# Eight transformer layers, alternating attention and feed-forward, over 512-token sequences

A Trainium2 kernel in raw Bass, and a series of changes to it. Each change is traced through the code, then its result is given.

The kernel takes batches of 512 tokens through up to eight layers, `attn0` to `ffn3`, each written as a generator that issues operations and yields. Two streams, each with 22 SBUF tiles `o.T` (seen as float32r through `o.R`) and four PSUM banks `o.P`, are interleaved by `Queues.merge`, which models start times and keeps the order of each stream on each engine. Every operation names the operations that it waits for; `number` and `emit` turn these into waits on one counting semaphore per engine, and each DMA has a semaphore of its own. `x` holds tokens on partitions; `norm` makes a feature-major copy by TensorE transposes, and the results are added back into `x`. Tile and bank reuse is ordered only by these named waits and by the order of each engine's queue, with `o.f` holding, for each bank, the operation that its next use waits for.

## The inputs

The reference program's inputs, by name, type and shape:

~~~text
L0_attn_hidden_states: float32 [8, 512, 128]
L0_attn_Wq: float32 [128, 128]
L0_attn_Wk: float32 [128, 128]
L0_attn_Wv: float32 [128, 128]
L0_attn_Wo: float32 [128, 128]
L0_ffn_Wv: float32 [128, 128]
L0_ffn_bv: float32 [128]
L0_ffn_Wg: float32 [8, 128]
L0_ffn_bg: float32 [8]
L0_ffn_Wp: float32 [8, 8, 128]
L0_ffn_alpha: float32 []
L0_ffn_g_r: float32 [8]
L0_ffn_b_r: float32 [8]
L0_ffn_g_c: float32 [8]
L0_ffn_b_c: float32 [8]
L0_ffn_W1: float32 [8, 32, 128]
L0_ffn_b1: float32 [8, 32]
L0_ffn_W2: float32 [8, 128, 32]
L0_ffn_b2: float32 [8, 128]
L1_attn_Wq: float32 [128, 128]
L1_attn_Wk: float32 [128, 128]
L1_attn_Wv: float32 [128, 128]
L1_attn_Wo: float32 [128, 128]
L1_attn_bo: float32 [128]
L1_attn_Wf: float32 [8, 64]
L1_attn_bf: float32 [64]
L1_ffn_router_w: float32 [16, 128]
L1_ffn_gate_up_proj: float32 [16, 128, 256]
L1_ffn_down_proj: float32 [16, 128, 128]
L1_ffn_shared_gate_w: float32 [512, 128]
L1_ffn_shared_up_w: float32 [512, 128]
L1_ffn_shared_down_w: float32 [128, 512]
L2_attn_WQ: float32 [128, 128]
L2_attn_WK: float32 [128, 128]
L2_attn_WV: float32 [128, 128]
L2_ffn_expert_sel: float32 [32, 128]
L2_ffn_keys: float32 [32, 128, 64]
L2_ffn_values: float32 [32, 64, 128]
L3_attn_norm1_w: float32 [128]
L3_attn_norm2_w: float32 [128]
L3_attn_dw_kernel: float32 [128, 1, 4]
L3_attn_dw_bias: float32 [128]
L3_attn_pw_w: float32 [128, 128]
L3_attn_pw_b: float32 [128]
L3_attn_x_proj_w: float32 [104, 8]
L3_attn_dt_proj_w: float32 [8, 8]
L3_attn_dt_proj_b: float32 [8]
L3_attn_A_log: float32 [16, 48]
L3_attn_out_proj_w: float32 [128, 128]
L3_attn_out_proj_b: float32 [128]
L3_attn_gate_w: float32 [256, 128]
L3_attn_up_w: float32 [256, 128]
L3_attn_down_w: float32 [128, 256]
L3_ffn_W_fc: float32 [512, 128]
L3_ffn_W_proj: float32 [128, 512]
~~~

## The kernel

This version passes the check below. Parts that the changes do not touch are left out, as marked.

~~~python
import numpy as np
import concourse.bass as bass
from concourse import mybir
from contextlib import ExitStack
NL = 8
D, T, NT = 128, 512, 4
BIGNEG = -1.7014118346046923e38
class Op:
    def __init__(self, eng, fn, waits, cost):
        self.eng, self.fn, self.waits, self.cost = eng, fn, waits, cost
        self.used, self.n, self.sem, self.end = False, 0, None, None
class Queues:
    NAMES = ("tensor", "vector", "scalar", "gpsimd", "sync")
    AFTER = dict(tensor=158, vector=92, scalar=116, gpsimd=26, sync=60)
    BEFORE = dict(tensor=72, vector=37, scalar=37, gpsimd=63, sync=70)
    def __init__(self):
        self.q = {e: [] for e in self.NAMES}
        self.free = {e: 0.0 for e in self.NAMES}
        self.into = None
    def put(self, eng, fn, *waits, sem=None, cost=100.0):
        flat = []
        for w in waits:
            flat += [w] if isinstance(w, Op) else [x for x in (w or []) if x is not None]
        for w in flat:
            w.used = True
        op = Op(eng, fn, flat, cost)
        op.sem = sem
        if self.into is None:
            self.place(op)
        else:
            self.into[eng].append(op)
        return op
    def start(self, op):
        t = self.free[op.eng]
        for w in op.waits:
            if w.end is None:
                return None
            t = max(t, w.end + self.BEFORE[op.eng])
        return t
    def place(self, op):
        t = self.start(op)
        self.free[op.eng] = t + (50.0 if op.sem is not None else op.cost)
        op.end = t + op.cost + self.AFTER[op.eng]
        self.q[op.eng].append(op)
    def merge(self, programs, ahead=120):
        held = [{e: [] for e in self.NAMES} for _ in programs]
        alive = [True] * len(programs)
        while True:
            for i, g in enumerate(programs):
                while alive[i] and sum(map(len, held[i].values())) < ahead:
                    self.into = held[i]
                    alive[i] = next(g, self) is not self
                    self.into = None
            best = None
            for i, h in enumerate(held):
                for e, ops in h.items():
                    if ops:
                        t = self.start(ops[0])
                        if t is None:
                            continue
                        key = (t // 200, ops[0].cost)
                        if best is None or key < best[0]:
                            best = (key, i, e)
            if best is None:
                break
            self.place(held[best[1]][best[2]].pop(0))
        assert not any(ops for h in held for ops in h.values())
    def number(self):
        for ops in self.q.values():
            n = 0
            for op in ops:
                if op.used and op.sem is None:
                    n += 1
                    op.n = n
    def emit(self, eng, name, sems):
        seen = {}
        for op in self.q[name]:
            need = {}
            for w in op.waits:
                key = w.sem if w.sem is not None else sems[w.eng]
                val = 16 if w.sem is not None else w.n
                if need.get(key.num, (None, 0))[1] < val:
                    need[key.num] = (key, val)
            for k, (s, val) in need.items():
# ... lines 85 to 92 left out
def program(nc, x_d, w_d, out_d, cols, groups):
    f32, bf16, f32r = mybir.dt.float32, mybir.dt.bfloat16, mybir.dt.float32r
    ALU, ACT, AX = mybir.AluOpType, mybir.ActivationFunctionType, mybir.AxisListType.X
    NB = x_d.shape[1] // T
    W = w_d.shape[1]
    Q = Queues()
    ctx = ExitStack()
    with ctx:
        def sb(name, shape, dt=f32):
            return ctx.enter_context(nc.sbuf_tensor(name, shape, dt))
        def sem(name):
            return ctx.enter_context(nc.semaphore(name))
# ... lines 105 to 110 left out
        def wv(name):
            a, b = cols[name]
            return wt[:, a:b]
        def width(ap):
            n = 1
            for z in ap.shape[1:]:
                n *= z
            return n
        def pe(fn, *w, cost):
            return Q.put("tensor", fn, *w, cost=cost)
        def dve(fn, *w, n=512):
            return Q.put("vector", fn, *w, cost=62 + 1.05 * n)
        def act(fn, *w, n=512, ptr=0):
            return Q.put("scalar", fn, *w, cost=52 + 0.833 * n + 93 * ptr)
        def pool(fn, *w, cost):
            return Q.put("gpsimd", fn, *w, cost=cost)
        def mm(out, l, r, start, stop, *w, loose=False):
            n = width(r)
            c = max(214, 1.676 * n) if r.dtype == f32 else max(56, 0.421 * n)
            return pe(lambda e: e.matmul(out, l, r, start=start, stop=stop, skip_group_check=loose), *w, cost=c)
        def tr(out, i, *w):
            n = i.shape[0]
            return pe(lambda e: e.transpose(out, i, wv("ident")[0:n, 0:n]), *w, cost=n * 0.86)
        def tt(out, a, b, op, *w):
            return dve(lambda e: e.tensor_tensor(out, a, b, op), *w, n=width(out))
        def ptt(out, a, b, op, *w):
            n = width(out)
            return pool(lambda e: e.tensor_tensor(out, a, b, op), *w, cost=160 * n + 300 if op == POW else 170 + 2.06 * n)
        def ts(out, a, s1, op0, s2, op1, *w):
            n = width(out) // 2 + 58 * sum(not isinstance(z, (int, float, type(None))) for z in (s1, s2))
            if op1 is None:
                return dve(lambda e: e.tensor_scalar(out, a, s1, None, op0), *w, n=n)
            return dve(lambda e: e.tensor_scalar(out, a, s1, s2, op0, op1), *w, n=n)
        def cp(out, a, *w):
            return dve(lambda e: e.tensor_copy(out, a), *w, n=width(out))
        def stt(out, a, s, b, op0, op1, *w):
            return dve(lambda e: e.scalar_tensor_tensor(out, a, s, b, op0, op1), *w, n=width(out))
        def red(out, a, op, *w, neg=None):
            return dve(lambda e: e.tensor_reduce(out, a, AX, op, negate=neg), *w, n=width(a))
        def rcp(out, a, *w):
            return dve(lambda e: e.reciprocal(out, a), *w, n=8 * width(out))
        def ac(out, a, f, *w, **kw):
            ptr = sum(not isinstance(z, (int, float)) for z in kw.values())
            return act(lambda e: e.activation(out, a, f, **kw), *w, n=width(out), ptr=ptr)
        MUL, ADD, SUB, MAX, LT, POW = ALU.mult, ALU.add, ALU.subtract, ALU.max, ALU.is_lt, ALU.pow
        COPY, IDN, EXP, TANH, SQR, RELU, LN, ABS = (ACT.Copy, ACT.Identity, ACT.Exp, ACT.Tanh, ACT.Square,
# ... lines 157 to 162 left out
        def load_x(b, *w):
            dst = xt[b % 3]
            return Q.put("sync", lambda e: e.dma_start(dst[:, :], x_d[:, b * T:(b + 1) * T]), *w, sem=s_x[b], cost=2500)
# ... lines 166 to 184 left out
        C = {}
        def bf3(dst1, dst2, dst3, src, r1, r2, *w):
            d = cp(dst1, src, *w)
            d = tt(r1, src, dst1, SUB, d)
            d = cp(dst2, r1, d)
            d = tt(r2, r1, dst2, SUB, d)
            return cp(dst3, r2, d)
        def select(dst, n, i):
            v = dst.rearrange("p (e f) -> p e f", f=i)
            b = lambda k: wv("ident")[:, k * n:k * n + n].unsqueeze(2).to_broadcast([128, n, i])
            d = tt(v, b(0), b(1), ADD, t_w[0])
            return tt(v, v, b(2), ADD, d)
        def consts(o, layer):
            if layer in C:
                return
            C[layer] = True
            if layer == "attn0":
                C["id"] = cp(identb[:, :], wv("ident"), t_w[0])
                C["mq"] = cp(mqb[:, :], wv("mneg"))
                z = pool(lambda e: e.memset(sst[:, :].bitcast(f32), 0.0), cost=450)
                C["sst"] = cp(sst[:, :].rearrange("p (g k c) -> p g k c", g=4, k=4)[:, :, 0:4:2, :],
                              wv("ident").rearrange("p (g c) -> p g c", g=4).unsqueeze(2).to_broadcast([128, 4, 2, 32]),
                              z, t_w[0])
            if layer == "ffn0":
                C["b1"] = ts(half_b1[:, :], wv("b1"), 0.5, MUL, None, None, t_w[1])
                a0 = ac(gb2[:, 0:1], wv("alpha"), EXP, t_w[1], scale=-1.0)
                a1 = ts(gb2[:, 1:2], gb2[:, 0:1], 1.0, ADD, None, None, a0)
                a2 = rcp(gb2[:, 2:3], gb2[:, 1:2], a1)
                ts(wv("gc"), wv("gc"), gb2[:, 2:3], MUL, None, None, a2)
                C["gb"] = ts(wv("bc"), wv("bc"), gb2[:, 2:3], MUL, None, None, a2)
                C["sel8"] = select(sel8[:, :], 8, 32)
            if layer == "attn1":
                lo, hi, raw = o.T[9][:, 0:256], o.T[9][:, 256:512], wv("a1f")
                d = cp(wfs[:, :], raw, t_w[2])
                d = tt(lo, raw, wfs[:, :].bitcast(f32), SUB, d)
                d = ts(hi, wfs[:, :].bitcast(f32), wv("hl")[:, 0:1], MUL, None, None, d)
                C["wfs"] = stt(wfs[:, :], lo, wv("hl")[:, 1:2], hi, MUL, ADD, d)
            if layer == "ffn1":
                for k in range(8):
                    c = slice(512 * k, 512 * k + 512)
                    raw, tmp = wv("f1gu")[:, c], o.R[13 + k % 4]
                    a = ac(tmp, raw, COPY, t_w[3], C["gu", k - 4] if k > 3 else None)
                    d = tt(gu_lo[:, c], raw, tmp.bitcast(f32), SUB, a)
                    C["gu", k] = ac(gu_hi[:, c], tmp.bitcast(f32), COPY, d)
            if layer == "ffn2":
                C["sel32"] = select(sel32[:, :], 32, 64)
            if layer == "attn3":
                for d_ in range(8):
                    C["rep"] = cp(repr_[:, 128 * d_:128 * d_ + 128].rearrange("p (h j) -> p h j", j=8),
                                  wv("ident").rearrange("p (h j) -> p h j", j=8)[:, :, d_:d_ + 1].to_broadcast([128, 16, 8]))
                m = mm(o.P[3][:, 0:128], wv("dtx"), wv("dtp"), True, True, t_w[6], o.f[3])
                o.f[3] = C["wdt"] = cp(wdt[:, :], o.P[3][:, 0:128], m)
                c0 = ac(negA[:, :], wv("Alog"), EXP, t_w[6])
                C["A"] = ts(negA[:, :], negA[:, :], -1.0, MUL, None, None, c0)
        class S:
            pass
        NTILE = 22
        def stream(s):
            o = S()
            o.P = [ctx.enter_context(nc.psum_tensor(f"P{s}{i}", [128, 512], f32)) for i in range(4)]
            base = -(-nc.sbuf_base // 32) * 32
            o.M = sb(f"M{s}", [128, NTILE * T])
            o.MR = nc.alloc_sbuf_tensor_at(f"MR{s}", [128, NTILE * T], f32r, offset=base)
            o.T = [o.M[:, i * T:(i + 1) * T] for i in range(NTILE)]
# ... lines 249 to 254 left out
        def tiles(o, a, b):
            return o.M[:, a * T:b * T]
        def bcol(ap):
            return ap.to_broadcast([128, 128])
        def v3(ap, a):
            return ap.rearrange("p (a b) -> p a b", a=a)
        def outs(o, b, h, w, first, last, *wait):
            for j in range(4):
                c = slice(128 * j, 128 * j + 128)
                m = mm(o.P[b][:, c], h[:, c], w, first and j == 0, last, *wait, o.f[b] if first else None, loose=True)
            return m
        def moments(o, rows, m):
            st = o.st
            s = [dve(lambda e, j=j: e.bn_stats(st[:, 6 * j:6 * j + 6], rows[:, 128 * j:128 * j + 128]), m, n=128)
                 for j in range(4)]
            for j in range(4):
                d = dve(lambda e, j=j: e.bn_aggr(st[:, 24 + 2 * j:26 + 2 * j], st[:, 6 * j:6 * j + 6]), s[j], n=8)
            mv = st[:, 24:32].rearrange("p (j c) -> p j c", c=2)
            return d, mv[:, :, 0], mv[:, :, 1]
        def to_features(o, xtok, b, dst, *w, scale=None):
            for j in range(4):
                m = tr(o.P[b][:, 128 * j:128 * j + 128], xtok[:, 128 * j:128 * j + 128], w[j if len(w) == 4 else 0], o.f[b])
            if scale is None:
                o.f[b] = a = ac(dst, o.P[b][:, :], COPY, m)
            else:
                o.f[b] = a = ac(dst, o.P[b][:, :], COPY, m, scale=scale)
            return a
        XT = NTILE - 1
        def norm(o, x, t_in, dst, xk=None):
            xk, st = o.T[XT] if xk is None else xk, o.st
            d, _, var = moments(o, x, t_in)
            d = ts(st[:, 32:36], var, 1e-5, ADD, None, None, d)
            o.rs = p = ptt(st[:, 36:40], st[:, 32:36], wv("mhalf")[:, 0:4], POW, d)
            d = []
            for j in range(4):
                c = slice(128 * j, 128 * j + 128)
                d.append(ts(xk[:, c], x[:, c], st[:, 24 + 2 * j:25 + 2 * j], SUB, st[:, 36 + j:37 + j], MUL, p))
            o.tt = d[3]
            if dst is not None:
                o.t = to_features(o, xk, 1, dst, *d)
            yield
        def rms(o, rows, t_in, dst, gain, of_norm=False):
            st, y = o.st, o.T[XT - 1]
            if of_norm:
# ... lines 299 to 313 left out
        def topk_left(o, vals, k, mx, rep, fill, t_in):
            for j in range(4):
                m = dve(lambda e, j=j: e.max(mx[:, j, :], vals[:, j, :]), t_in, n=40)
            m = dve(lambda e: e.memset(mx[:, :, k:8], -3.0e38), m, n=32)
            for j in range(4):
                r = dve(lambda e, j=j: e.match_replace(rep[:, j, :], mx[:, j, :], vals[:, j, :], fill), m, n=40)
            return m, r
# ... lines 321 to 338 left out
        def parts(o, w, xn, b, hi, lo, scale, *wait):
            P, f = o.P, o.f
            m = mm(P[b][:, :], wv(w), xn[:, :], True, True, o.t, f[b], *wait)
            a = ac(hi[:, :], P[b][:, :], COPY, m, scale=scale)
            f[b] = d = stt(lo[:, :], P[b][:, :], scale, hi.bitcast(f32), MUL, SUB, a)
            return d
        def stack(o, hi, lo, g, b, dst, t_hl, *wait):
            P, f = o.P, o.f
            mm(P[b][0:96, :], sst[:, 128 * g:128 * g + 96], hi[:, :], True, False, t_hl, f[b], C["sst"])
            m = mm(P[b][0:96, :], sst[:, 128 * g + 32:128 * g + 128], lo[:, :], False, True)
            f[b] = a = ac(dst[0:96, :], P[b][0:96, :], COPY, m, *wait)
            return a, m
        def attn0(o, x, t_in):
# ... lines 352 to 366 left out
            def stack_q(g):
                tqs[g], mq[0] = stack(o, kst[1], qst[3], g, 2 + g % 2, qst[g], thl)
            def spread_k(g):
                args = (v3(kst[g % 2][0:96, :], 4),
                        ks.bitcast(f32)[0:96, 128 * g:128 * g + 128].unsqueeze(1).to_broadcast([96, 4, 128]),
                        wv("hms")[0:96, :].unsqueeze(2).to_broadcast([96, 4, 128]), MUL, tks_,
                        used[g - 2] if g > 1 else mq[0] if g else None)
                tks[g] = ptt(*args) if g else tt(*args)
# ... lines 375 to 391 left out
            def weigh(n):
                g, w = n // 4, n % 4
                b = n % 2
                r = red(negm[:, w, 4 * g:4 * g + 4], v3(P[b][:, :], 4), MAX, tm[n], neg=True)
                for h in range(4):
                    f[b] = ac(pq[b][:, 128 * h:128 * h + 128], P[b][:, 128 * h:128 * h + 128], EXP, r,
                              te[n - 2] if n > 1 else None, bias=negm[:, w, 4 * g + h:4 * g + h + 1])
# ... lines 399 to 443 left out
        def silu_times(g, other, th, s, dst, t_g, t_oth, *fr):
            a = ac(th, g, TANH, t_g, *fr, scale=0.5)
            d = stt(s, th, 1.0, g, ADD, MUL, a)
            return d, stt(dst, s, 0.5, other, MUL, MUL, d, t_oth)
        def gates_to_rows(o, g, n, gp, r1, r2, b, dst, z, t_in):
            gv = gp.rearrange("p (j c) -> p j c", j=4)
            d = bf3(gv[:, :, 0:n], gv[:, :, n:2 * n], gv[:, :, 2 * n:3 * n], g, r1, r2, z, t_in)
            for j in range(4):
                m = mm(o.P[b][:, 128 * j:128 * j + 128], gv[:, j, :], identb[:, :], True, True, d, o.f[b])
            o.f[b] = a = ac(dst, o.P[b][:, :], COPY, m)
            return a
        def bfw(tile, i=0):
            return tile[:, 256 * i:256 * i + 256].bitcast(bf16)
# ... lines 457 to 468 left out
            def hidden(c):
                m = mm(P[3][:, :], wv("f0w1")[:, 128 * c:128 * c + 128], VT[:, :], True, True, f[3], tv)
                a0 = ac(hb[:, :], P[3][:, :], IDN, m, ts1[0], bias=wv("b1")[:, c:c + 1])
                f[3] = ta[c] = ac(th[:, :], P[3][:, :], TANH, a0, C["b1"], scale=0.5, bias=half_b1[:, c:c + 1])
            def swish(c):
                ts1[c] = stt(s1[c][:, :], th[:, :], 1.0, hb[:, :], ADD, MUL, ta[c])
# ... lines 475 to 539 left out
        def attn1(o, x, t_in):
# ... lines 541 to 546 left out
            R_ = o.R[10:17]
# ... lines 548 to 553 left out
            def bank():
                nonlocal turn
                turn ^= 1
                return turn
# ... lines 558 to 576 left out
            for u in range(8):
                g, i = u // 2, u % 2
                if u < 7:
                    features(u + 1)
                if i == 1 and g < 2:
                    tks[g + 2], ml = stack(o, R_[0], R_[5], g + 2, bank(), kst[g % 2], thl, mk[g])
                for j in range(2):
                    for c in (2 * g, 2 * g + 1):
                        h = c // 4
                        done[u] = mm(P[2 + h][:, 72 * (c % 4):72 * (c % 4) + 72],
                                     kf[i][:, 256 * j + 128 * (c % 2):256 * j + 128 * (c % 2) + 128],
                                     va[:, 2 * i + j, 8 * h:8 * h + 8, :].rearrange("p h c -> p (h c)"),
                                     i == 0 and j == 0 and c % 4 == 0, i == 1 and j == 1, tkf[u], tv, f[2 + h], loose=True)
                if u == 5:
                    tq = parts(o, "a1q", xn, bank(), R_[6], R_[5], 1.0, ml, to)
                if u >= 6:
                    tqs[u - 6], _ = stack(o, R_[6], R_[5], u - 6, bank(), qst[u - 6], tq, to)
                if u == 3:
                    f[2] = tkv0 = tt(kvm[:, 0:4, :], v3(P[2][:, 0:288], 4), v3(wv("kvmask"), 4), MUL, done[u])
                yield
            f[3] = tkv1 = tt(kvm[:, 4:8, :], v3(P[3][:, 0:288], 4), v3(wv("kvmask"), 4), MUL, done[7])
            used = [None, None]
            last = [None, None]
            ta = [None] * 8
            mq = [None] * 4
            def qfeat(c):
                b, g = bank(), c // 2
                mq[g] = m = mm(P[b][:, :], wfs[0:98, 128 * (c % 2):128 * (c % 2) + 128], qst[g % 2][0:98, :], True, True,
                               tqs[g], to, f[b])
                f[b] = ta[c] = ac(qf[c % 2][:, :], P[b][:, :], RELU, m, used[c % 2])
            qfeat(0)
            yield
            for c in range(8):
                if c < 7:
                    qfeat(c + 1)
                if c % 2 == 0 and 2 <= c < 6:
                    tqs[c // 2 + 1], _ = stack(o, R_[6], R_[5], c // 2 + 1, bank(), qst[(c // 2 + 1) % 2], tq, mq[c // 2 - 1])
                g = c // 4
                used[c % 2] = last[g] = mm(P[2 + g][0:72, :], kvm[:, c, :], qf[c % 2][:, :], c % 4 == 0, c % 4 == 3,
                                           ta[c], tkv1 if g else tkv0, f[2 + g])
                yield
            m = heads_out(o, wv("a1o"), oA, oB, qf[0], qf[1], 1e-6, last)
            f[3] = o.t = tt(x, x, P[3][:, :], ADD, m, tbo)
            yield
        def ffn1(o, x, t_in):
            P, f, Tt, sm = o.P, o.f, o.T, o.sm
            xn, xk, xh, xl = Tt[0], Tt[XT], o.R[11], o.R[12]
            th, s1, t1, tm = [Tt[2], Tt[3]], [Tt[4], Tt[5]], [Tt[6], Tt[7]], [Tt[8], Tt[9]]
            mp, mT = bfw(Tt[10], 0), bfw(Tt[10], 1)
            z = pool(lambda e: e.memset(mp.bitcast(f32), 0.0), t_in, cost=300)
            yield from norm(o, x, t_in, xn[:, :])
            tx = o.t
            for j in range(4):
                m = mm(P[1][:, 16 * j:16 * j + 16], xn[:, 128 * j:128 * j + 128], wv("f1r"), True, True, tx, f[1], t_w[3])
            f[1] = d = cp(sm[:, 8:72], P[1][:, 0:64], m)
            lg = sm[:, 8:72].rearrange("p (j e) -> p j e", j=4)
# ... lines 633 to 653 left out
            def expert(b, c):
                mm(P[b][:, :], gu_hi[:, c:c + 128], xl[:, :], True, False, f[b], txs, C["gu", c // 512])
                mm(P[b][:, :], gu_lo[:, c:c + 128], xh[:, :], False, False)
                return mm(P[b][:, :], gu_hi[:, c:c + 128], xh[:, :], False, True)
            def up(u):
                i = u % 2
                if u < 4:
                    mg = mm(P[2][:, :], wv("f1sg")[:, 128 * u:128 * u + 128], xn[:, :], True, True, f[2])
                    mu = mm(P[3][:, :], wv("f1su")[:, 128 * u:128 * u + 128], xn[:, :], True, True, f[3])
                    f[2], f[3] = silu_times(P[2][:, :], P[3][:, :], th[i][:, :], s1[i][:, :], tm[i][:, :], mg, mu, um[i])
                    tready[i] = f[3]
                else:
                    e = u - 4
                    mg, mu = expert(2, 256 * e), expert(3, 256 * e + 128)
                    mk = mm(P[1][:, :], bcol(identb[:, e:e + 1]), mT, True, True, tmT, f[1])
                    f[2], f[3] = silu_times(P[2][:, :], P[3][:, :], th[i][:, :], s1[i][:, :], t1[i][:, :], mg, mu, um[i])
                    f[1] = tready[i] = tt(tm[i][:, :], t1[i][:, :], P[1][:, :], MUL, f[3], mk, um[i])
            up(0)
            yield
            for u in range(20):
# ... lines 674 to 678 left out
                yield
                w = wv("f1sd")[:, 128 * u:128 * u + 128] if u < 4 else wv("f1d")[:, 128 * (u - 4):128 * (u - 4) + 128]
                um[i] = m = outs(o, 0, tm[i], w, u == 0, u == 19, tready[i])
                yield
            f[0] = o.t = tt(x, x, P[0][:, :], ADD, m)
            yield
        def attn2(o, x, t_in):
            P, f, Tt, sm = o.P, o.f, o.T, o.sm
            xn, qT, kT, Vs = Tt[0], Tt[1], Tt[2], Tt[3]
            s_ = tiles(o, 4, 6)[:, 0:768].rearrange("p (i k) -> p i k", i=4)
            vw = tiles(o, 6, 8).rearrange("p (i d) -> p i d", i=8)
            pT = tiles(o, 8, 10).rearrange("p (i d) -> p i d", i=8)
            sc = float(128.0 ** -0.5)
            yield from norm(o, x, t_in, xn[:, :])
            tx = o.t
            m = mm(P[0][:, :], wv("a2q"), xn[:, :], True, True, tx, f[0], t_w[4])
            f[0] = tq = ac(qT[:, :], P[0][:, :], COPY, m, scale=sc)
            m = mm(P[1][:, :], wv("a2k"), xn[:, :], True, True, f[1])
            f[1] = tk = ac(kT[:, :], P[1][:, :], COPY, m)
            ds_ = red(sm[:, 8:9], xn[:, :], ADD, tx)
            yield
            m = mm(P[2][:, 0:128], bcol(sm[:, 8:9]), wv("a2v"), True, True, ds_, f[2])
            f[2] = tvs = ac(Vs[:, 0:128], P[2][:, 0:128], COPY, m)
            k0 = [0, 96, 224, 320]
            for i in range(4):
                m = mm(P[3][:, 128 * i:128 * i + 128], xn[:, k0[i]:k0[i] + 128], wv("a2v"), True, True, f[3])
            f[3] = ac(vw[:, 0:4, :], v3(P[3][:, :], 4), COPY, m)
            yield
            for i in range(4):
# ... lines 708 to 713 left out
            for i in range(4):
                m = mm(P[2][0:64, 128 * i:128 * i + 128], xn[:, k0[i] + 128:k0[i] + 192], wv("a2v"), True, True, f[2])
            f[2] = tvw = ac(vw[0:64, 4:8, :], v3(P[2][0:64, :], 4), COPY, m)
            yield
            d = red(sm[:, 12:16], s_, MAX, d, neg=True)
            a = ac(sm[:, 16:20], sm[:, 12:16], EXP, d)
            for i in range(4):
                a = ac(s_[:, i, :], s_[:, i, :], EXP, d, bias=sm[:, 12 + i:13 + i], accum_out=sm[:, 20 + i:21 + i])
            d = stt(sm[:, 24:28], sm[:, 16:20], 320.0, sm[:, 20:24], MUL, ADD, a)
            d = rcp(sm[:, 28:32], sm[:, 24:28], d)
            dd = tt(sm[:, 32:36], sm[:, 16:20], sm[:, 28:32], MUL, d)
            dn = [ts(s_[:, i, :], s_[:, i, :], sm[:, 16 + i:17 + i], SUB, sm[:, 28 + i:29 + i], MUL, d) for i in range(4)]
            for i in range(4):
                c = x[:, 128 * i:128 * i + 128]
                dd = stt(c, Vs[:, 0:128], sm[:, 32 + i:33 + i], c, MUL, ADD, dd, tvs)
            yield
            for i in range(4):
                m = tr(P[0][:, 128 * i:128 * i + 128], s_[:, i, 0:128], dn[i], f[0])
            f[0] = ac(pT[:, 0:4, :], v3(P[0][:, :], 4), COPY, m)
            for i in range(4):
                m = tr(P[1][0:64, 128 * i:128 * i + 128], s_[:, i, 128:192], f[1])
            f[1] = tp = ac(pT[0:64, 4:8, :], v3(P[1][0:64, :], 4), COPY, m)
            yield
            for i in range(4):
                c = P[2][:, 128 * i:128 * i + 128]
                mm(c, pT[:, i, :], vw[:, i, :], True, False, tp, tvw, f[2])
                m = mm(c, pT[0:64, 4 + i, :], vw[0:64, 4 + i, :], False, True)
            f[2] = o.t = tt(x, x, P[2][:, :], ADD, m, dd)
            yield
        def ffn2(o, x, t_in):
            P, f, Tt, sm = o.P, o.f, o.T, o.sm
            xn = Tt[0]
            rl, hg = Tt[1:5], [Tt[6], Tt[7]]
            z = pool(lambda e: e.memset(bfw(Tt[5], 0).bitcast(f32), 0.0), t_in, cost=300)
            yield from norm(o, x, t_in, xn[:, :])
            tx = o.t
            for j in range(4):
                m = mm(P[1][:, 32 * j:32 * j + 32], xn[:, 128 * j:128 * j + 128], wv("f2s"), True, True, tx, f[1], t_w[5])
            ga, tmp = sm[:, 8:136], sm[:, 136:264]
            f[1] = a = ac(tmp, P[1][:, 0:128], EXP, m, scale=-1.0)
            d = ts(tmp, tmp, 1.0, ADD, None, None, a)
            d = rcp(ga, tmp, d)
            gv = ga.rearrange("p (j e) -> p j e", j=4)
            mx = sm[:, 264:296].rearrange("p (j e) -> p j e", j=4)
            rep = sm[:, 136:264].rearrange("p (j e) -> p j e", j=4)
            _, r = topk_left(o, gv, 4, mx, rep, 0.0, d)
            d = tt(ga, ga, sm[:, 136:264], SUB, r, d)
            gT = bfw(Tt[5], 1)
            r4 = lambda k: Tt[8][:, 128 * k:128 * k + 128].rearrange("p (j e) -> p j e", j=4)
            um = [None, None]
            trl, th = [None] * 4, [None] * 16
            def key(c):
                m = mm(P[2][:, :], wv("f2k")[:, 128 * c:128 * c + 128], xn[:, :], True, True, f[2], tx)
                f[2] = trl[c % 4] = ac(rl[c % 4][:, :], P[2][:, :], RELU, m, th[c - 4] if c > 3 else None)
            def gate(c):
                b = (1, 3)[c % 2]
                m = mm(P[b][:, :], sel32[:, 128 * c:128 * c + 128], gT, True, True, tgT, f[b], C["sel32"])
                f[b] = th[c] = tt(hg[c % 2][:, :], rl[c % 4][:, :], P[b][:, :], MUL, m, trl[c % 4], um[c % 2])
            for c in range(3):
                key(c)
            yield
            tgT = gates_to_rows(o, gv, 32, bfw(Tt[5], 0), r4(0), r4(1), 1, gT, z, d)
            gate(0)
            yield
            for c in range(16):
                if c < 13:
                    key(c + 3)
                if c < 15:
                    gate(c + 1)
                yield
                um[c % 2] = m = outs(o, 0, hg[c % 2], wv("f2v")[:, 128 * c:128 * c + 128], c == 0, c == 15, th[c])
                yield
            f[0] = o.t = tt(x, x, P[0][:, :], ADD, m)
            yield
        def attn3(o, x, t_in):
# ... lines 789 to 809 left out
            def chunk_b(c):
                b = (0, 3)[c % 2]
                m = mm(P[b][:, :], wv("WB")[:, 128 * c:128 * c + 128], xh[:, :], True, True, th_, f[b])
                f[b] = d = cp(Bc[c][:, :], P[b][:, :], m) if c < 4 else ac(Bc[c][:, :], P[b][:, :], COPY, m)
                return d
            chunk_b(0)
# ... lines 816 to 818 left out
            chunk_b(2)
            dw = ts(Tt[13][:, :], Tt[12][:, :], 1.0, ADD, None, None, az)
            act(lambda e: e.preload_act_table_set("natural_log_exp_and_others"), n=1500)
            al = ac(Tt[14][:, :], Tt[13][:, :], LN, dw)
            ae = ac(Tt[15][:, :], Tt[14][:, :], EXP, al, scale=-1.0)
            tB = [chunk_b(c) for c in (3, 4, 5)]
            d = stt(Tt[12][:, :], Tt[13][:, :], -1.0, Tt[12][:, :], ADD, SUB, dw, az)
            d = tt(Tt[12][:, :], Tt[12][:, :], Tt[15][:, :], MUL, d, ae)
            d = tt(Tt[14][:, :], Tt[14][:, :], Tt[12][:, :], SUB, d)
            tdt = stt(dt[:, :], Tt[11][:, :], 0.0, Tt[14][:, :], MAX, ADD, d)
            d = cp(dr[0], dt[:, :], tdt)
            tdu = tt(du[:, :], dt[:, :], xh[:, :], MUL, tdt, th_)
            d1 = tt(dr[1], dt[:, :], dr[0].bitcast(f32), SUB, d)
            d = cp(dr[2], du[:, :], tdu)
            d2 = tt(dr[3], du[:, :], dr[2].bitcast(f32), SUB, d)
            yield
            NR = 3
            sc, hm_, xm = [None] * 2, [None] * NR, [None]
            dtr = [Tt[2], Tt[3]]
            udt, udu = [None, None], [None, None]
            tdtr, tdub, txg = [None] * 8, [None] * 8, [None] * 8
            def rep(d_, j):
                R = repr_[:, 128 * d_:128 * d_ + 128]
                mm(P[0][:, :], R, dr[j], True, False, d2 if j else d1, f[0], C["rep"])
                return mm(P[0][:, :], R, dr[j + 1], False, True)
            def rep_dt(d_, m):
                f[0] = tdtr[d_] = ac(dtr[d_ % 2][:, :], P[0][:, :], COPY, m, udt[d_ % 2])
            def rep_du(d_, m):
                f[0] = tdub[d_] = ac(dub[d_ % 2][:, :], P[0][:, :], COPY, m, udu[d_ % 2])
            def out_y(d_):
                xm[0] = mm(P[3][:, :], wv("sumd")[:, 8 - d_:136 - d_], xg[:, :], d_ == 0, d_ == 7, txg[d_], f[3])
                return xm[0]
            def gather(n, ts_):
                d_, c = n // 6, n % 6
                i = d_ % 2
                g = 1 + i
                hm_[n % NR] = m = mm(P[g][:, :], wv("WC")[:, 128 * c:128 * c + 128], bb[n % NR][:, :], c == 0, c == 5, ts_, f[g])
                if c == 5:
                    f[g] = m
            def times_x(d_, m):
                f[1 + d_ % 2] = txg[d_] = tt(xg[:, :], xh[:, :], P[1 + d_ % 2][:, :], MUL, m, xm[0])
            rep_dt(0, rep(0, 0))
            rep_du(0, rep(0, 2))
            yield
            ts_ = None
            for n in range(48):
                d_, c = n // 6, n % 6
                i, k = d_ % 2, n % NR
                ta = ac(aa[n % 2][:, :], dtr[i][:, :], EXP, tdtr[d_], sc[n % 2], C["A"], scale=negA[:, c:c + 1])
                if c == 5:
                    tb_ = tt(bb[k][:, :], dub[i][:, :], Bc[c][:, :], MUL, tdub[d_], tB, hm_[k])
                    udt[i], udu[i] = ta, [tb_, tbp]
                else:
                    tbp = tb_ = ptt(bb[k][:, :], dub[i][:, :], Bc[c][:, :], MUL, tdub[d_], tB, hm_[k])
                if d_ < 7:
                    if c == 2:
                        rep_dt(d_ + 1, mr)
                    if c == 4:
                        rep_du(d_ + 1, mr)
                if n:
                    gather(n - 1, ts_)
                if d_ < 7:
                    if c == 1:
                        mr = rep(d_ + 1, 0)
                    if c == 3:
                        mr = rep(d_ + 1, 2)
                if c == 3 and d_:
                    out_y(d_ - 1)
                sc[n % 2] = ts_ = dve(lambda e, k=k, q=n % 2: e.tensor_tensor_scan(
                    bb[k][:, :], aa[q][:, :], bb[k][:, :], 0.0, MUL, ADD), ta, tb_)
                if c == 1 and d_:
                    times_x(d_ - 1, f[1 + (d_ - 1) % 2])
                yield
            gather(47, ts_)
            times_x(7, f[2])
            m = out_y(7)
            y = Tt[2]
            f[3] = a = ac(y[:, :], P[3][:, :], COPY, m)
            m = outs(o, 1, y, wv("a3o"), True, True, a)
            x1, h2 = Tt[3], Tt[4]
            f[1] = tx1 = tt(x1[:, :], xk[:, :], P[1][:, :], ADD, m, txk)
            yield
            yield from rms(o, x1, tx1, h2[:, :], wv("n2w"))
            th2 = o.t
            for c in range(2):
                mg = mm(P[2][:, :], wv("a3g")[:, 128 * c:128 * c + 128], h2[:, :], True, True, th2, f[2])
                mu = mm(P[3][:, :], wv("a3u")[:, 128 * c:128 * c + 128], h2[:, :], True, True, f[3])
                t1 = Tt[5 + c]
                f[2], f[3] = silu_times(P[2][:, :], P[3][:, :], Tt[7 + c][:, :], Tt[9][:, :], t1[:, :], mg, mu)
                m = outs(o, 0, t1, wv("a3d")[:, 128 * c:128 * c + 128], c == 0, c == 1, f[3])
                yield
            d = ptt(x, x, x1[:, :], ADD, t_in, tx1)
            f[0] = o.t = tt(x, x, P[0][:, :], ADD, m, d)
            yield
        def ffn3(o, x, t_in):
            P, f, Tt = o.P, o.f, o.T
            xn, r, n0, n1, tmp, accu = Tt[0], [Tt[1], Tt[2]], Tt[3], [Tt[4], Tt[5]], Tt[6], Tt[7]
            yield from norm(o, x, t_in, xn[:, :])
            tx = o.t
            um = [None, None]
            tr_ = [None, None]
            def up(c):
                i = c % 2
                b = 2 + i
                m = mm(P[b][:, :], wv("f3c")[:, 128 * c:128 * c + 128], xn[:, :], True, True, tx, f[b], t_w[7])
                f[b] = a = ac(r[i][:, :], P[b][:, :], RELU, m, um[i])
                tr_[i] = ac(r[i][:, :], r[i][:, :], SQR, a)
            up(0)
            for c in range(4):
                if c < 3:
                    up(c + 1)
                i = c % 2
                um[i] = m = outs(o, 0, r[i], wv("f3p")[:, 128 * c:128 * c + 128], c == 0, c == 3, tr_[i])
                yield
            f[0] = a = ac(n0[:, :], P[0][:, :], COPY, m, scale=-1.0)
            d_acc = ts(accu[:, :], n0[:, :], -1.0, LT, None, None, a)
            cur, d = n0, a
            yield
            for k in range(4):
                nx = n1[k % 2]
                d1 = stt(tmp[:, :], cur[:, :], 0.9, n0[:, :], MUL, ADD, d, d_acc)
                d = stt(nx[:, :], cur[:, :], -1.0, tmp[:, :], LT, ADD, d1)
                d_acc = stt(accu[:, :], nx[:, :], -1.0, accu[:, :], LT, ADD, d, d_acc)
                cur = nx
                yield
            o.t = stt(x, accu[:, :], 0.2, x, MUL, ADD, d_acc)
            yield
        LAYERS = [attn0, ffn0, attn1, ffn1, attn2, ffn2, attn3, ffn3][:NL]
        t_out = []
        def run(s, o):
            for b in todo:
                x = xt[b % 3][:, :]
                t = [t_x[b], o.t, t_w[0]]
                for layer in LAYERS:
                    consts(o, layer.__name__)
# ... lines 954 to 968 left out
        def _(e):
            Q.emit(e, "sync", sems)
        @block.tensor
        def _(e):
            Q.emit(e, "tensor", sems)
        @block.vector
        def _(e):
            Q.emit(e, "vector", sems)
        @block.scalar
        def _(e):
            Q.emit(e, "scalar", sems)
        @block.gpsimd
        def _(e):
            Q.emit(e, "gpsimd", sems)
def layout(I):
    f = np.float32
    cols, parts, groups, at = {}, [], [], 0
    def add(name, a):
        nonlocal at
        a = np.asarray(a, f)
        full = np.zeros((128, a.shape[1]), f)
        full[:a.shape[0]] = a
        cols[name] = (at, at + a.shape[1])
        parts.append(full)
        at += a.shape[1]
    def group():
        groups.append((groups[-1][1] if groups else 0, at))
    def lhs(w):
        return np.ascontiguousarray(np.asarray(w).T)
    def rows(v):
        return np.broadcast_to(np.asarray(v).reshape(1, -1), (128, np.asarray(v).size))
    def col(v, n=1):
        return np.tile(np.asarray(v).reshape(-1), n).reshape(-1, 1)
    def bd(blk):
        blk = np.asarray(blk)
        n = blk.shape[1]
        z = np.zeros((128, 16 * n), f)
        for h in range(16):
            z[8 * h:8 * h + 8, n * h:n * h + n] = blk
        return z
    def chunks(w):
        w = np.asarray(w)
        c = w.shape[0] // 128
        return w.reshape(c, 128, w.shape[1]).transpose(1, 0, 2).reshape(128, -1)
    def thrice(w):
        return np.concatenate([w[:, 32 * (i // 3):32 * (i // 3) + 32] for i in range(12)], 1)
# ... lines 1015 to 1026 left out
    add("f0v", lhs(I["L0_ffn_Wv"]))
    add("f0bv", col(I["L0_ffn_bv"]))
    add("f0rp", np.concatenate([lhs(I["L0_ffn_Wg"]), lhs(np.asarray(I["L0_ffn_Wp"]).reshape(64, 128))], 1))
    add("f0bg", rows(I["L0_ffn_bg"]))
    add("gr", rows(I["L0_ffn_g_r"]))
    add("br", rows(I["L0_ffn_b_r"]))
    add("gc", rows(I["L0_ffn_g_c"]))
    add("bc", rows(I["L0_ffn_b_c"]))
    add("alpha", rows(I["L0_ffn_alpha"]))
    add("f0w1", lhs(np.asarray(I["L0_ffn_W1"]).reshape(256, 128)))
    add("b1", np.asarray(I["L0_ffn_b1"]).reshape(2, 128).T)
    add("f0w2", chunks(np.asarray(I["L0_ffn_W2"]).transpose(0, 2, 1).reshape(256, 128)))
    b2 = np.zeros((128, 256), f)
    for e in range(8):
        b2[32 * (e % 4), 128 * (e // 4):128 * (e // 4) + 128] = np.asarray(I["L0_ffn_b2"])[e]
    add("f0b2", b2)
    group()
    for n, k in (("a1q", "Wq"), ("a1k", "Wk"), ("a1v", "Wv"), ("a1o", "Wo")):
        add(n, np.asarray(I["L1_attn_" + k]))
    add("a1bo", rows(I["L1_attn_bo"]))
    wf = np.zeros((98, 256), f)
    for r in range(12):
        h = r % 4
        wf[8 * r:8 * r + 8, 64 * h:64 * h + 64] = np.asarray(I["L1_attn_Wf"])
    wf[96:98] = np.tile(np.asarray(I["L1_attn_bf"]), 4)
    add("a1f", wf)
    hl = np.zeros((128, 2), f)
    hl[0:64, 0] = hl[96, 0] = hl[64:96, 1] = hl[97, 1] = 1
    add("hl", hl)
# ... lines 1056 to 1064 left out
    add("f1sd", chunks(lhs(I["L1_ffn_shared_down_w"])))
    add("f1gu", np.asarray(I["L1_ffn_gate_up_proj"]).transpose(1, 0, 2).reshape(128, -1))
    add("f1d", np.asarray(I["L1_ffn_down_proj"]).transpose(1, 0, 2).reshape(128, -1))
    group()
# ... lines 1069 to 1106 left out
def kernel(**inputs):
# ... lines 1108 to 1110 left out
    B = x.shape[0]
# ... lines 1112 to 1115 left out
    x_d = nc.dram_tensor("in_x", xT.shape, f32, kind="ExternalInput").ap()
    w_d = nc.dram_tensor("in_w", w.shape, f32, kind="ExternalInput").ap()
    out_d = nc.dram_tensor("out_0", xT.shape, f32, kind="ExternalOutput").ap()
# ... lines 1119 to 1123 left out
~~~

## The check

Each version is built for the chip and then run in the instruction-level simulator with its race detector on. The run must end, and the outputs must be finite and agree with the reference within bounds. A version can fail by a data race (a PSUM bank conflict among them), a semaphore race, a deadlock, NaN or inf, wrong values, a read of memory that it has not written, or a refusal by the build. The simulator fills memory that was never written with NaN and refuses most reads of bytes that still belong to an earlier tile.

## Change 1, to the kernel above

This one passes the check and is taken as given; a later change starts from it.

~~~diff
--- before.py
+++ after.py
@@ -9,6 +9,7 @@
     def __init__(self, eng, fn, waits, cost):
         self.eng, self.fn, self.waits, self.cost = eng, fn, waits, cost
         self.used, self.n, self.sem, self.end = False, 0, None, None
+        self.rank = cost
 class Queues:
     NAMES = ("tensor", "vector", "scalar", "gpsimd", "sync")
     AFTER = dict(tensor=158, vector=92, scalar=116, gpsimd=26, sync=60)
@@ -58,7 +59,7 @@
                         t = self.start(ops[0])
                         if t is None:
                             continue
-                        key = (t // 200, ops[0].cost)
+                        key = ((t + 15 * i) // 200, ops[0].rank)
                         if best is None or key < best[0]:
                             best = (key, i, e)
             if best is None:
@@ -219,23 +220,24 @@
                 d = tt(lo, raw, wfs[:, :].bitcast(f32), SUB, d)
                 d = ts(hi, wfs[:, :].bitcast(f32), wv("hl")[:, 0:1], MUL, None, None, d)
                 C["wfs"] = stt(wfs[:, :], lo, wv("hl")[:, 1:2], hi, MUL, ADD, d)
-            if layer == "ffn1":
-                for k in range(8):
-                    c = slice(512 * k, 512 * k + 512)
-                    raw, tmp = wv("f1gu")[:, c], o.R[13 + k % 4]
-                    a = ac(tmp, raw, COPY, t_w[3], C["gu", k - 4] if k > 3 else None)
-                    d = tt(gu_lo[:, c], raw, tmp.bitcast(f32), SUB, a)
-                    C["gu", k] = ac(gu_hi[:, c], tmp.bitcast(f32), COPY, d)
-            if layer == "ffn2":
+            if layer == "later":
                 C["sel32"] = select(sel32[:, :], 32, 64)
-            if layer == "attn3":
                 for d_ in range(8):
                     C["rep"] = cp(repr_[:, 128 * d_:128 * d_ + 128].rearrange("p (h j) -> p h j", j=8),
                                   wv("ident").rearrange("p (h j) -> p h j", j=8)[:, :, d_:d_ + 1].to_broadcast([128, 16, 8]))
+            if layer == "attn3":
                 m = mm(o.P[3][:, 0:128], wv("dtx"), wv("dtp"), True, True, t_w[6], o.f[3])
                 o.f[3] = C["wdt"] = cp(wdt[:, :], o.P[3][:, 0:128], m)
                 c0 = ac(negA[:, :], wv("Alog"), EXP, t_w[6])
                 C["A"] = ts(negA[:, :], negA[:, :], -1.0, MUL, None, None, c0)
+        def split_gu(o, k):
+            if ("gu", k) in C:
+                return
+            c = slice(512 * k, 512 * k + 512)
+            raw, i = wv("f1gu")[:, c], 9 if k % 2 else 19
+            a = ac(o.R[i], raw, COPY, t_w[3])
+            d = tt(gu_lo[:, c], raw, o.R[i].bitcast(f32), SUB, a)
+            C["gu", k] = ac(gu_hi[:, c], o.R[i].bitcast(f32), COPY, d)
         class S:
             pass
         NTILE = 22
@@ -262,6 +264,7 @@
             for j in range(4):
                 c = slice(128 * j, 128 * j + 128)
                 m = mm(o.P[b][:, c], h[:, c], w, first and j == 0, last, *wait, o.f[b] if first else None, loose=True)
+                m.rank = 858
             return m
         def moments(o, rows, m):
             st = o.st
@@ -591,6 +594,7 @@
                     tq = parts(o, "a1q", xn, bank(), R_[6], R_[5], 1.0, ml, to)
                 if u >= 6:
                     tqs[u - 6], _ = stack(o, R_[6], R_[5], u - 6, bank(), qst[u - 6], tq, to)
+                split_gu(o, u)
                 if u == 3:
                     f[2] = tkv0 = tt(kvm[:, 0:4, :], v3(P[2][:, 0:288], 4), v3(wv("kvmask"), 4), MUL, done[u])
                 yield
@@ -612,6 +616,8 @@
                 if c % 2 == 0 and 2 <= c < 6:
                     tqs[c // 2 + 1], _ = stack(o, R_[6], R_[5], c // 2 + 1, bank(), qst[(c // 2 + 1) % 2], tq, mq[c // 2 - 1])
                 g = c // 4
+                if c == 3:
+                    consts(o, "later")
                 used[c % 2] = last[g] = mm(P[2 + g][0:72, :], kvm[:, c, :], qf[c % 2][:, :], c % 4 == 0, c % 4 == 3,
                                            ta[c], tkv1 if g else tkv0, f[2 + g])
                 yield
@@ -882,7 +888,7 @@
                         mr = rep(d_ + 1, 0)
                     if c == 3:
                         mr = rep(d_ + 1, 2)
-                if c == 3 and d_:
+                if c == 5 and d_:
                     out_y(d_ - 1)
                 sc[n % 2] = ts_ = dve(lambda e, k=k, q=n % 2: e.tensor_tensor_scan(
                     bb[k][:, :], aa[q][:, :], bb[k][:, :], 0.0, MUL, ADD), ta, tb_)
~~~

## Change 2, to the kernel above

~~~diff
--- before.py
+++ after.py
@@ -688,6 +688,7 @@
             s_ = tiles(o, 4, 6)[:, 0:768].rearrange("p (i k) -> p i k", i=4)
             vw = tiles(o, 6, 8).rearrange("p (i d) -> p i d", i=8)
             pT = tiles(o, 8, 10).rearrange("p (i d) -> p i d", i=8)
+            dg = Tt[10].rearrange("p (i d) -> p i d", i=4)
             sc = float(128.0 ** -0.5)
             yield from norm(o, x, t_in, xn[:, :])
             tx = o.t
@@ -724,8 +725,7 @@
             dd = tt(sm[:, 32:36], sm[:, 16:20], sm[:, 28:32], MUL, d)
             dn = [ts(s_[:, i, :], s_[:, i, :], sm[:, 16 + i:17 + i], SUB, sm[:, 28 + i:29 + i], MUL, d) for i in range(4)]
             for i in range(4):
-                c = x[:, 128 * i:128 * i + 128]
-                dd = stt(c, Vs[:, 0:128], sm[:, 32 + i:33 + i], c, MUL, ADD, dd, tvs)
+                dd = ts(dg[:, i, :], wv("ident"), sm[:, 32 + i:33 + i], MUL, None, None, dd)
             yield
             for i in range(4):
                 m = tr(P[0][:, 128 * i:128 * i + 128], s_[:, i, 0:128], dn[i], f[0])
@@ -736,9 +736,10 @@
             yield
             for i in range(4):
                 c = P[2][:, 128 * i:128 * i + 128]
-                mm(c, pT[:, i, :], vw[:, i, :], True, False, tp, tvw, f[2])
-                m = mm(c, pT[0:64, 4 + i, :], vw[0:64, 4 + i, :], False, True)
-            f[2] = o.t = tt(x, x, P[2][:, :], ADD, m, dd)
+                mm(c, vw[:, i, :], pT[:, i, :], True, False, tp, tvw, f[2])
+                mm(c, vw[0:64, 4 + i, :], pT[0:64, 4 + i, :], False, False)
+                m = mm(c, Vs[:, 0:128], dg[:, i, :], False, True, tvs, dd)
+            f[2] = o.t = tt(x, x, P[2][:, :], ADD, m)
             yield
         def ffn2(o, x, t_in):
             P, f, Tt, sm = o.P, o.f, o.T, o.sm
@@ -905,9 +906,9 @@
                 mu = mm(P[3][:, :], wv("a3u")[:, 128 * c:128 * c + 128], h2[:, :], True, True, f[3])
                 t1 = Tt[5 + c]
                 f[2], f[3] = silu_times(P[2][:, :], P[3][:, :], Tt[7 + c][:, :], Tt[9][:, :], t1[:, :], mg, mu)
-                m = outs(o, 0, t1, wv("a3d")[:, 128 * c:128 * c + 128], c == 0, c == 1, f[3])
-                yield
-            d = ptt(x, x, x1[:, :], ADD, t_in, tx1)
+                m = mm(P[0][:, :], wv("a3d")[:, 128 * c:128 * c + 128], t1[:, :], c == 0, c == 1, f[3], f[0])
+                yield
+            d = tt(x, x, x1[:, :], ADD, t_in, tx1)
             f[0] = o.t = tt(x, x, P[0][:, :], ADD, m, d)
             yield
         def ffn3(o, x, t_in):
@@ -928,7 +929,7 @@
                 if c < 3:
                     up(c + 1)
                 i = c % 2
-                um[i] = m = outs(o, 0, r[i], wv("f3p")[:, 128 * c:128 * c + 128], c == 0, c == 3, tr_[i])
+                um[i] = m = mm(P[0][:, :], wv("f3p")[:, 128 * c:128 * c + 128], r[i][:, :], c == 0, c == 3, tr_[i], f[0])
                 yield
             f[0] = a = ac(n0[:, :], P[0][:, :], COPY, m, scale=-1.0)
             d_acc = ts(accu[:, :], n0[:, :], -1.0, LT, None, None, a)
@@ -1043,7 +1044,7 @@
     group()
     for n, k in (("a1q", "Wq"), ("a1k", "Wk"), ("a1v", "Wv"), ("a1o", "Wo")):
         add(n, np.asarray(I["L1_attn_" + k]))
-    add("a1bo", rows(I["L1_attn_bo"]))
+    add("a1bo", col(I["L1_attn_bo"]))
     wf = np.zeros((98, 256), f)
     for r in range(12):
         h = r % 4
~~~

The change swaps the matmul operands that form the outputs of `attn2`, `attn3` and `ffn3`, adds the `attn2` mean term through a diagonal `dg`, moves an add to VectorE, and stores `a1bo` as a column. Two things are to be checked: whether the blocks in `P[2]` and `P[0]` have the axis order of the `x` they update, and whether the reader of `a1bo` expects one column.

`outs`, still used by `ffn1` and `ffn2`, makes `h[:, c]` the stationary operand. The TensorE page of the Trainium skill defines a matmul as `lhsT.T @ rhs`, so 128 tokens become partitions and features become columns. `tt(x, x, P[0][:, :], ADD, m)` adds that to `x`, and `moments` takes its statistics along each 128-column block. `x` has tokens on partitions.

The new `mm(c, vw[:, i, :], pT[:, i, :], ...)` has features as stationary columns, so each `P[2]` block has features on partitions; `Vs` against `dg` gives the same order. `tt(x, x, P[2][:, :], ADD, m)` adds a transposed block. `attn3` with `a3d` and `ffn3` with `f3p` turn `P[0]` the same way, and `x1` in `attn3` stays token-major.

`rows` put value `f` of `a1bo` in column `f` of all partitions; `col` puts it on partition `f` in one column, a value per token for such an `x`. The diff changes no reader with it; that reader is among the lines left out, and one made for a row would now get one column. No operation stops on a transposed sum, so all of them reach the comparison of the output, and its values are wrong.

Verdict: it gives wrong values.

Result: the version gave wrong values.

~~~text
output 0 (8, 512, 128): relative error 1.301e+00 (under 2e-2 is asked for); farthest at (1, 129, 103): -64.00951385498047 for 30.95423698425293
~~~

## Change 3, on top of change 1

~~~diff
--- before.py
+++ after.py
@@ -59,7 +59,7 @@
                         t = self.start(ops[0])
                         if t is None:
                             continue
-                        key = ((t + 15 * i) // 200, ops[0].rank)
+                        key = ((t + 20 * i) // 100, ops[0].rank)
                         if best is None or key < best[0]:
                             best = (key, i, e)
             if best is None:
@@ -834,14 +834,14 @@
             tdt = stt(dt[:, :], Tt[11][:, :], 0.0, Tt[14][:, :], MAX, ADD, d)
             d = cp(dr[0], dt[:, :], tdt)
             tdu = tt(du[:, :], dt[:, :], xh[:, :], MUL, tdt, th_)
-            d1 = tt(dr[1], dt[:, :], dr[0].bitcast(f32), SUB, d)
+            d1 = ptt(dr[1], dt[:, :], dr[0].bitcast(f32), SUB, d)
             d = cp(dr[2], du[:, :], tdu)
             d2 = tt(dr[3], du[:, :], dr[2].bitcast(f32), SUB, d)
             yield
             NR = 3
             sc, hm_, xm = [None] * 2, [None] * NR, [None]
             dtr = [Tt[2], Tt[3]]
-            udt, udu = [None, None], [None, None]
+            udt, udu = [[tdu, d1], d2], [None, None]
             tdtr, tdub, txg = [None] * 8, [None] * 8, [None] * 8
             def rep(d_, j):
                 R = repr_[:, 128 * d_:128 * d_ + 128]
@@ -888,7 +888,7 @@
                         mr = rep(d_ + 1, 0)
                     if c == 3:
                         mr = rep(d_ + 1, 2)
-                if c == 5 and d_:
+                if c == 3 and d_:
                     out_y(d_ - 1)
                 sc[n % 2] = ts_ = dve(lambda e, k=k, q=n % 2: e.tensor_tensor_scan(
                     bb[k][:, :], aa[q][:, :], bb[k][:, :], 0.0, MUL, ADD), ta, tb_)
~~~

The change narrows `merge`'s window and enlarges its stream offset, moves `d1` to GpSimd, seeds `udt` with `tdu`, `d1` and `d2`, and returns `out_y` to `c == 3`. Two things are to be checked: whether the seeded `udt` makes `rep_dt` wait for all earlier readers of the tiles behind `dtr`, and whether `d1`'s operands and destination are ordered against the other engines by its one wait.

`put` flattens lists of waits, so `rep_dt(0, ...)` waits on `m`, `tdu` and `d1`. `dt` and `du` are bound in the lines left out, and `dtr` may take over their tiles. The readers of `dt` are `cp(dr[0], ...)` and `tdu` on VectorE and `d1` on GpSimd. The `cp` is ahead of `tdu` in a queue that the PSUM page of the Trainium skill calls strict FIFO, and `d1` waits on it as well. All three are covered. `udt[1]` is `d2`, the last VectorE reader of `du`, and `rep_dt(1, ...)` waits on it. From `c == 5` on, `udt[i] = ta` names the last exponential that read `dtr[i]`.

`d1` reads `dt` and `dr[0]`. Its wait `d` is the `cp` that wrote `dr[0]`, and that `cp` waited on `tdt`, the writer of `dt`, so both operands are complete. The one operation of its stream on VectorE that it no longer follows is `tdu`, whose operands are `du`, `dt` and `xh`, so `dr[1]` is as free as before. Its result `dr[1]` is read by the second matmul of `rep(d_, 0)`, behind a first matmul that waits on `d1`.

With `out_y` at `c == 3`, product `d_ - 1` is written at `c == 1` and read two steps later; the next `times_x` waits on `xm[0]`. The new key still takes each stream's own head, so every named wait stands.

Verdict: it passes the check.

Result: the version passed the check.

## Change 4, to the kernel above

~~~diff
--- before.py
+++ after.py
@@ -688,6 +688,7 @@
             s_ = tiles(o, 4, 6)[:, 0:768].rearrange("p (i k) -> p i k", i=4)
             vw = tiles(o, 6, 8).rearrange("p (i d) -> p i d", i=8)
             pT = tiles(o, 8, 10).rearrange("p (i d) -> p i d", i=8)
+            dg = Tt[10].rearrange("p (i d) -> p i d", i=4)
             sc = float(128.0 ** -0.5)
             yield from norm(o, x, t_in, xn[:, :])
             tx = o.t
@@ -724,8 +725,7 @@
             dd = tt(sm[:, 32:36], sm[:, 16:20], sm[:, 28:32], MUL, d)
             dn = [ts(s_[:, i, :], s_[:, i, :], sm[:, 16 + i:17 + i], SUB, sm[:, 28 + i:29 + i], MUL, d) for i in range(4)]
             for i in range(4):
-                c = x[:, 128 * i:128 * i + 128]
-                dd = stt(c, Vs[:, 0:128], sm[:, 32 + i:33 + i], c, MUL, ADD, dd, tvs)
+                dd = ts(dg[:, i, :], wv("ident"), sm[:, 32 + i:33 + i], MUL, None, None, dd)
             yield
             for i in range(4):
                 m = tr(P[0][:, 128 * i:128 * i + 128], s_[:, i, 0:128], dn[i], f[0])
@@ -736,9 +736,10 @@
             yield
             for i in range(4):
                 c = P[2][:, 128 * i:128 * i + 128]
-                mm(c, pT[:, i, :], vw[:, i, :], True, False, tp, tvw, f[2])
-                m = mm(c, pT[0:64, 4 + i, :], vw[0:64, 4 + i, :], False, True)
-            f[2] = o.t = tt(x, x, P[2][:, :], ADD, m, dd)
+                mm(c, vw[:, i, :], pT[:, i, :], True, False, tp, tvw, f[2])
+                mm(c, vw[0:64, 4 + i, :], pT[0:64, 4 + i, :], False, False)
+                m = mm(c, Vs[:, 0:128], dg[:, i, :], False, True, tvs, dd)
+            f[2] = o.t = tt(x, x, P[2][:, :], ADD, m)
             yield
         def ffn2(o, x, t_in):
             P, f, Tt, sm = o.P, o.f, o.T, o.sm
~~~

The change swaps the operands of the `attn2` output matmuls and adds the mean term by a third matmul of `Vs` with a scaled identity `dg` in `Tt[10]`, instead of updating `x` on VectorE. Two things are to be checked: whether `dg` overlaps nothing live and is complete before its matmul, and whether each `P[2]` block has the axis order of the `x` block it is added to.

`attn2` uses tiles 0 to 3, `s_` in 4 and 5, `vw` in 6 and 7 and `pT` in 8 and 9, so `Tt[10]` is beside them all. `ffn1` held `mp` and `mT` there; its last VectorE addition waits on the final `outs`, behind every matmul that read `mT`, and `dg` is written on VectorE after that. The four `ts` form a chain through `dd`, and the third matmul waits on the last of them. `dg` is whole and free.

A matmul computes `lhsT.T @ rhs`. `pT` holds keys by tokens, and `vw` keys by features. With `vw[:, i, :]` now stationary, `P[2][:, 128 * i:128 * i + 128]` has features on partitions and tokens on columns. `Vs` against `dg[:, i, :]` gives the same order, so the three terms agree among themselves.

`x` is the other way round: `outs` in `ffn1` and `ffn2` puts tokens on partitions, and `moments` normalises along columns. `tt(x, x, P[2][:, :], ADD, m)` gives token `p`, feature `q` the value meant for token `q`, feature `p` in each 128 by 128 block. Every later layer starts from that `x`, and the output values are wrong.

Verdict: it gives wrong values.

Result: the version gave wrong values.

~~~text
output 0 (8, 512, 128): relative error 4.057e-02 (under 2e-2 is asked for); farthest at (1, 131, 6): -37.53837585449219 for -32.653541564941406
~~~
